# A change to a kernel

A Trainium2 kernel in Tile. Each change is traced through the code before it is run; then its result is given, and at the end why.

## The inputs

From the reference program:

~~~python
kernel_name = 'mk_seq_postln_d1_jaxref_r8_6560d0'
~~~

The reference program's inputs, by name, type and shape:

~~~text
L0_attn_x: float32 [8, 1024, 128]
L0_attn_in_proj_w: float32 [128, 772]
L0_attn_conv_w: float32 [4, 512]
L0_attn_conv_b: float32 [512]
L0_attn_norm_w: float32 [256]
L0_attn_out_proj_w: float32 [256, 128]
L0_attn_dt_bias: float32 [4]
L0_attn_A_log: float32 [4]
L0_attn_D: float32 [4]
L0_ffn_router_w: float32 [128, 14]
L0_ffn_rms_w: float32 [14, 128]
L0_ffn_w1: float32 [14, 128, 256]
L0_ffn_w2: float32 [14, 256, 128]
L0_ffn_rms_w_s: float32 [2, 128]
L0_ffn_w1_s: float32 [2, 128, 256]
L0_ffn_w2_s: float32 [2, 256, 128]
~~~

## The kernel

This version passes the check below.

~~~python
from contextlib import ExitStack, nullcontext
import concourse.bass as bass
import concourse.tile as tile
from concourse import mybir
from concourse.masks import make_identity
from concourse._compat import with_exitstack
F32 = mybir.dt.float32
F16 = mybir.dt.float16
BF = mybir.dt.bfloat16
I32 = mybir.dt.int32
U32 = mybir.dt.uint32
AF = mybir.ActivationFunctionType
ALU = mybir.AluOpType
AX = mybir.AxisListType
PSUM = bass.MemoryType.PSUM
P = 128
NCK = 8
LB = P * NCK
NE = 14
XS = 256.0
HS = 4096.0
WS = 4096.0
class Stream:
    def __init__(self, gen, n, tc=None, boost=0):
        self.gen, self.n, self.done, self.alive = gen, float(n), 0, True
        self.tc, self.boost = tc, boost
        self.knot = (0, 0.0)
        self.off = 0.0
    def at(self):
        if self.off:
            return self.off + (1.0 - self.off) * self.done / self.n
        n0, f0 = self.knot
        if self.done < n0:
            return f0 * self.done / n0
        return f0 + (1.0 - f0) * (self.done - n0) / (self.n - n0)
    def step(self):
        try:
            with self.tc.high_priority(offset=self.boost) if self.boost else nullcontext():
                next(self.gen)
            self.done += 1
        except StopIteration:
            self.alive = False
def merge(streams):
    streams = [s for s in streams if s is not None]
    while True:
        live = [s for s in streams if s.alive]
        if not live:
            return
        min(live, key=lambda s: s.at()).step()
@with_exitstack
def mamba_moe_kernel(
    ctx: ExitStack,
    tc: tile.TileContext,
    x,
    in_w,
    conv_w,
    conv_b,
    norm_w,
    out_w,
    dt_bias,
    a_log,
    d_skip,
    router_w,
    rms_w,
    w1,
    w2,
    rms_ws,
    w1s,
    w2s,
    out,
    segs=None,
    boosts=(100, 100),
    b3=100,
    fl=0.1,
    fx=0.4,
    fn=1.0,
    ex=3,
    eh=0,
    ey=0,
    offc=0.0,
    gd=True,
    m3=True,
    mt=True,
    LAG=3,
    NL=2,
    pre=(4, 6, 6),
    cs=3,
    ygb=5,
    rb=2,
    wb=10,
    off=0.5,
    spm=True,
):
    nc = tc.nc
    NB = x.shape[0]
    if segs is None:
        segs = [2] * ((NB - 2) // 2) + [1] * (2 - NB % 2) if NB > 2 else [1] * NB
    seg_lo = [sum(segs[:i]) for i in range(len(segs))]
    seg_end = [lo + n - 1 for lo, n in zip(seg_lo, segs)]
    seg_of = [i for i, n in enumerate(segs) for _ in range(n)]
    xf = x.rearrange("b l d -> (b l) d")
    of = out.rearrange("b l d -> (b l) d")
    def pool(name, bufs, **kw):
        return ctx.enter_context(tc.tile_pool(name=name, bufs=bufs, **kw))
    cp = pool("const", 1)
    sp = pool("work", 2)
    pp = pool("ps", 1, space=PSUM)
    def psk(name):
        return pp.tile([P, 512], F32, tag="k", name=name, bufs=4)
    def psu(name):
        return pp.tile([P, 512], F32, tag="u", name=name, bufs=1)
    def pst(name):
        return pp.tile([P, 512], F32, tag="t", name=name, bufs=1)
    def mm(o, l, r, start=True, stop=True):
        return nc.tensor.matmul(o, lhsT=l, rhs=r, start=start, stop=stop)
    class Order:
        cur = None
        group = []
        prev = []
    def table(kind, bi):
        ins = bi.ins
        if Order.cur != kind:
            Order.prev, Order.group, Order.cur = Order.group, [], kind
        info = mybir.DependencyInfo(mybir.DependencyClass.NoSync, mybir.DependencyReason.DATA)
        deps = Order.prev if not Order.group else Order.group[:1]
        for d in deps:
            tc.add_manual_dep(ins, d.name, info, reason="activation table order")
        Order.group.append(ins)
        return bi
    def silu(o, i, scale=1.0):
        return table("S", nc.scalar.activation(o, i, AF.Silu, scale=scale))
    def exp(o, i, scale=1.0):
        return table("E", nc.scalar.activation(o, i, AF.Exp, scale=scale))
    marks = {}
    def behind(key):
        return tc.issue_after(marks[key]) if key in marks else nullcontext()
    B = [dict() for _ in range(NB)]
    def load_x(b):
        xT = B[b]["xT"] = sp.tile([P, 2, 2, 4, P], F16, tag="xT", name=f"xT{b}", bufs=3)
        for h in range(2):
            first = b == 0 and h == 1
            xt = sp.tile([P, 512], F32, tag="cq" if first else "xt", name=f"xt{b}_{h}", bufs=3 if first else 1)
            nc.sync.dma_start(
                xt.rearrange("p (c d) -> p c d", d=P), xf[b * LB + h * 512 : b * LB + (h + 1) * 512, :].rearrange("(c p) d -> p c d", p=P)
            )
            x16 = sp.tile([P, 2, 512], F16, tag="yt" if first else "x16", name=f"x16_{b}_{h}", bufs=2 if first else 1)
            nc.scalar.activation(x16[:, 0, :], xt, AF.Copy, scale=XS)
            nc.vector.scalar_tensor_tensor(x16[:, 1, :], xt, XS, x16[:, 0, :], ALU.mult, ALU.subtract)
            marks["x"] = nc.sync.dma_start_transpose(xT[:, h].rearrange("p s c d -> p (s c) d"), x16.rearrange("p s n -> p (s n)")).ins
            yield
    wi_raw = sp.tile([P, 772], F32, tag="act", name="wi_raw", bufs=3)
    first_x = load_x(0)
    next(first_x)
    nc.sync.dma_start(wi_raw, in_w)
    next(first_x)
    ident = cp.tile([P, P], F32, name="ident")
    make_identity(nc, ident)
    cmask = sp.tile([P, P], F32, tag="cq", name="cmask", bufs=3)
    nc.gpsimd.memset(cmask, 1.0)
    nc.gpsimd.affine_select(out=cmask, in_=cmask, compare_op=ALU.is_ge, fill=0.0, base=0, pattern=[[1, P]], channel_multiplier=-1)
    tri_i = cp.tile([P, P], BF, name="tri_i")
    nc.vector.tensor_copy(tri_i, cmask)
    tri_s = cp.tile([P, P], BF, name="tri_s")
    nc.vector.tensor_tensor(tri_s, cmask, ident, ALU.subtract)
    ident_b = cp.tile([P, P], BF, name="ident_b")
    nc.vector.tensor_copy(ident_b, ident)
    negm = cp.tile([P, 4, P], BF, name="negm")
    nc.gpsimd.memset(negm, 0.0)
    nc.gpsimd.affine_select(out=negm, in_=negm, compare_op=ALU.is_ge, fill=-30000.0, base=0, pattern=[[0, 4], [1, P]], channel_multiplier=-1)
    ones = cp.tile([P, P], BF, name="ones")
    nc.vector.memset(ones, 1.0)
    def selector(name, shape, pattern, off):
        t = cp.tile(shape, BF, name=name)
        nc.gpsimd.memset(t, 0.0)
        for s in range(3):
            nc.gpsimd.affine_select(out=t, in_=t, compare_op=ALU.not_equal, fill=1.0, base=-off - 4 * s, pattern=pattern, channel_multiplier=1)
        return t
    NR = 36
    sel_i = selector("sel_i", [NR, 4, P], [[-1, 4], [0, P]], 0)
    sel_j = selector("sel_j", [NR, 4, P], [[-1, 4], [0, P]], 12)
    sel_e = selector("sel_e", [NR, 2, 2, 64], [[-2, 2], [-1, 2], [0, 64]], 24)
    wi_s = sp.tile([P, 772], F32, tag="act", name="wi_s", bufs=3)
    nc.scalar.activation(wi_s, wi_raw, AF.Copy, scale=WS)
    wi = cp.tile([P, 2, 772], F16, name="wi")
    nc.vector.tensor_copy(wi[:, 0, :], wi_s)
    nc.vector.tensor_tensor(wi[:, 1, :], wi_s, wi[:, 0, :], ALU.subtract)
    dtb = cp.tile([P, 4], F32, name="dtb")
    nc.sync.dma_start(dtb, dt_bias.partition_broadcast(P))
    alog = cp.tile([P, 4], F32, name="alog")
    nc.sync.dma_start(alog, a_log.partition_broadcast(P))
    aneg = cp.tile([P, 4], F32, name="aneg")
    exp(aneg, alog)
    nc.vector.tensor_scalar_mul(aneg, aneg, -1.0)
    cw_raw = cp.tile([P, 4, 4], F32, name="cw_raw")
    for k in range(4):
        nc.sync.dma_start(cw_raw[:, k, :], conv_w[k].rearrange("(c p) -> p c", p=P))
    cw = cp.tile([P, 4, 4], F32, name="cw")
    nc.vector.tensor_scalar_mul(cw, cw_raw, 1.0 / (XS * WS))
    cb = cp.tile([P, 4], F32, name="cb")
    nc.sync.dma_start(cb, conv_b.rearrange("(c p) -> p c", p=P))
    drow = cp.tile([P, 4], F32, name="drow")
    nc.sync.dma_start(drow, d_skip.partition_broadcast(P))
    dvec = cp.tile([P, 2], F32, name="dvec")
    for k in range(2):
        nc.vector.tensor_copy(dvec[64 * k : 64 * k + 64, :], drow[64 * k : 64 * k + 64, k:4:2])
    nw = cp.tile([P, 2], F32, name="nw")
    nc.sync.dma_start(nw, norm_w.rearrange("(c p) -> p c", p=P))
    wo = cp.tile([P, 2, P], F32, name="wo")
    nc.sync.dma_start(wo, out_w.rearrange("(c p) m -> p c m", p=P))
    for q in range(2):
        nc.vector.tensor_scalar_mul(wo[:, q, :], wo[:, q, :], nw[:, q : q + 1])
    wr_s = cp.tile([P, NE], F32, name="wr_s")
    nc.sync.dma_start(wr_s, router_w)
    nc.vector.tensor_scalar_mul(wr_s, wr_s, WS)
    wr = cp.tile([P, 2, NE], F16, name="wr")
    nc.vector.tensor_copy(wr[:, 0, :], wr_s)
    nc.vector.tensor_tensor(wr[:, 1, :], wr_s, wr[:, 0, :], ALU.subtract)
    rwr = cp.tile([P, NE + 2], F32, name="rwr")
    nc.sync.dma_start(rwr[:, 0:NE], rms_w.rearrange("e d -> d e"))
    nc.sync.dma_start(rwr[:, NE : NE + 2], rms_ws.rearrange("e d -> d e"))
    w1sh = cp.tile([P, 2, 2, 256], F16, name="w1sh")
    wdr = tc.dram_tile([NE * P, 512], F32, name="wdr")
    w2sh = cp.tile([P, 2, 2, P], F32, name="w2sh")
    nc.sync.dma_start(w2sh, w2s.rearrange("e (k p) d -> p e k d", p=P))
    rw4 = cp.tile([P, NE + 2], F32, name="rw4")
    nc.vector.tensor_scalar_mul(rw4, rwr, WS)
    def split_w1(src, ie, hi, lo):
        t = sp.tile([P, 256], F32, tag="yt", name=f"wp{ie}", bufs=2)
        nc.sync.dma_start(t, src)
        nc.scalar.activation(t, t, AF.Copy, scale=rw4[:, ie : ie + 1])
        nc.scalar.copy(hi, t)
        nc.gpsimd.tensor_tensor(lo, t, hi, ALU.subtract)
    def prep_stream():
        for e in range(2):
            split_w1(w1s[e], NE + e, w1sh[:, e, 0, :], w1sh[:, e, 1, :])
            yield
        for e in range(NE):
            w = sp.tile([P, 512], F32, tag="wt", name=f"we{e}", bufs=wb)
            wh = w[:, 0:256].bitcast(F16)
            split_w1(w1[e], e, wh[:, 0:256], wh[:, 256:512])
            nc.sync.dma_start(w[:, 256:512].rearrange("p (k d) -> p k d", d=P), w2[e].rearrange("(k p) d -> p k d", p=P))
            nc.sync.dma_start(wdr[e * P : (e + 1) * P, :], w)
            yield
    iota_i = cp.tile([P, NE], I32, name="iota_i")
    nc.gpsimd.iota(iota_i, pattern=[[1, NE]], base=0, channel_multiplier=0)
    iota_e = cp.tile([P, NE], F32, name="iota_e")
    nc.vector.tensor_copy(iota_e, iota_i)
    zrow = cp.tile([P, 256], F16, name="zrow")
    nc.gpsimd.memset(zrow, 0.0)
    slots = cp.tile([P, NB, 2, NCK], F32, name="slots")
    picks = cp.tile([P, NB, 2, NCK], F32, name="picks")
    gates = cp.tile([P, NB, 2, NCK], F32, name="gates")
    lall = cp.tile([P, 2, NCK, NE], F32, name="lall")
    mx8 = cp.tile([P, 2, NCK, 8], F32, name="mx8")
    magic = cp.tile([P, 16], I32, name="magic")
    nc.gpsimd.memset(magic, 0x5F3759DF)
    rtoks = [cp.tile([P, NCK, P], BF, name=f"rtok{i}") for i in range(1)]
    for r in rtoks:
        nc.gpsimd.memset(r, 0.0)
    xbufs, ybufs, cnts, ntls = [], [], [], []
    for i, n in enumerate(segs):
        nt = (2 * n * LB + NE * (P - 1)) // P
        xbufs.append(tc.dram_tile([nt * P, 256], F16, name=f"xbuf{i}"))
        ybufs.append(tc.dram_tile([nt * P, P], F32, name=f"ybuf{i}"))
        ntls.append(nt)
        ct = cp.tile([P, NE], F32, name=f"cnt{i}")
        nc.gpsimd.memset(ct, 0.0)
        cnts.append(ct)
    sidx = cp.tile([P, NB, 2, NCK], I32, name="sidx")
    resd = tc.dram_tile([NB * LB, P], F32, name="resd")
    def rsqrt(eng, y, a, n):
        t = sp.tile([P, 16], I32, tag="rsq_i", name="rsq_i", bufs=4)[:, 0:n]
        u = sp.tile([P, 16], F32, tag="rsq_u", name="rsq_u", bufs=4)[:, 0:n]
        nc.vector.tensor_scalar(t, a.bitcast(I32), 1, None, ALU.logical_shift_right)
        nc.vector.tensor_tensor(t, magic[:, 0:n], t, ALU.subtract)
        src = t.bitcast(F32)
        for k in range(3):
            eng.tensor_tensor(u, src, src, ALU.mult)
            eng.scalar_tensor_tensor(u, u, -0.5, a, ALU.mult, ALU.mult)
            eng.scalar_tensor_tensor(y, u, 1.5, src, ALU.add, ALU.mult)
            src = y
    tabs, scats = {}, {}
    def st1a(b):
        d = B[b]
        for _ in first_x if b == 0 else load_x(b):
            yield
        xT = d["xT"]
        if b in seg_lo:
            i = seg_lo.index(b)
            with behind("x"):
                nc.sync.dma_start(
                    xbufs[i].rearrange("(k p) d -> p k d", p=P), zrow[:, None, :].to_broadcast([P, ntls[i], 256])
                )
        yield
        pd = psk(f"pdt{b}")
        pdv = pd[:, 0:32].rearrange("p (c h) -> p c h", h=4)
        for c in range(NCK):
            for n, (i, j) in enumerate(((0, 0), (0, 1), (1, 0))):
                mm(pdv[:, c, :], xT[:, c // 4, i, c % 4, :], wi[:, j, 768:772], n == 0, n == 2)
        xd = sp.tile([P, NCK, 4], F32, tag="xd", name=f"xd{b}", bufs=2)
        nc.vector.scalar_tensor_tensor(xd, pdv, 1.0 / (XS * WS), dtb[:, None, :].to_broadcast([P, NCK, 4]), ALU.mult, ALU.add)
        d["xd"] = xd
        yield
    def soft(b):
        d = B[b]
        xd = d["xd"]
        shp = [P, NCK, 4]
        def t(n):
            return sp.tile(shp, F32, tag="sf_" + n, name=f"sf_{n}{b}", bufs=1)
        nab, u = t("nab"), t("u")
        nc.vector.scalar_tensor_tensor(nab, xd, -1.0, xd, ALU.mult, ALU.min)
        exp(u, nab)
        den, rec, s, s2, p = t("den"), t("rec"), t("s"), t("s2"), t("p")
        nc.vector.tensor_scalar_add(den, u, 2.0)
        nc.vector.reciprocal(rec, den)
        nc.vector.tensor_tensor(s, u, rec, ALU.mult)
        nc.vector.tensor_tensor(s2, s, s, ALU.mult)
        nc.vector.tensor_scalar_mul(p, s2, 1.0 / 15.0)
        for k in (13, 11, 9, 7, 5, 3):
            nc.vector.scalar_tensor_tensor(p, p, 1.0 / k, s2, ALU.add, ALU.mult)
        nc.vector.scalar_tensor_tensor(p, p, 1.0, s, ALU.add, ALU.mult)
        mpos = t("mpos")
        nc.vector.tensor_scalar_max(mpos, xd, 0.0)
        dt = sp.tile(shp, F32, tag="dt", name=f"dt{b}", bufs=2)
        nc.vector.scalar_tensor_tensor(dt, p, 2.0, mpos, ALU.mult, ALU.add)
        d["dt"] = dt
        a, r = t("a"), t("r")
        nc.vector.tensor_tensor(a, dt, aneg[:, None, :].to_broadcast(shp), ALU.mult)
        nc.vector.tensor_scalar_max(a, a, -104.0)
        a3 = sp.tile([P, 3, 32], BF, tag="a3", name=f"a3_{b}", bufs=2)
        af, rf = a.rearrange("p c h -> p (c h)"), r.rearrange("p c h -> p (c h)")
        nc.vector.tensor_copy(a3[:, 0, :], af)
        nc.vector.tensor_tensor(rf, af, a3[:, 0, :], ALU.subtract)
        nc.vector.tensor_copy(a3[:, 1, :], rf)
        nc.vector.tensor_tensor(a3[:, 2, :], rf, a3[:, 1, :], ALU.subtract)
        pc = psu(f"pcum{b}")
        for k, w in ((0, tri_i), (1, ones)):
            for n in range(3):
                mm(pc[:, k * 32 : k * 32 + 32], w, a3[:, n, :], n == 0, n == 2)
        cum, tot = (pc[:, k * 32 : k * 32 + 32].rearrange("p (c h) -> p c h", h=4) for k in range(2))
        k3 = sp.tile([P, 3, NCK, 4], F32, tag="k3", name=f"k3_{b}", bufs=1)
        nc.vector.tensor_copy(k3[:, 0], cum)
        nc.vector.tensor_scalar_mul(k3[:, 1], cum, -1.0)
        exp(k3[:, 2], cum)
        wd = t("wd")
        nc.vector.tensor_tensor(wd, tot, k3[:, 0], ALU.subtract)
        ew = sp.tile(shp, F32, tag="ew", name=f"ew{b}", bufs=2)
        exp(ew, wd)
        d["ew"] = ew
        et = sp.tile(shp, F32, tag="et", name=f"et{b}", bufs=2)
        exp(et, tot)
        d["et"] = et
        rt = rtoks[0]
        rv = rt[:, :, 0:NR].rearrange("p c (k s h) -> p s k c h", k=3, s=3)
        r3 = sp.tile([P, 3, NCK, 4], F32, tag="r3", name=f"r3_{b}", bufs=1)
        for k in range(3):
            nc.vector.tensor_copy(rv[:, 0, k], k3[:, k])
            nc.vector.tensor_tensor(r3[:, k], k3[:, k], rv[:, 0, k], ALU.subtract)
            nc.vector.tensor_copy(rv[:, 1, k], r3[:, k])
            marks["soft"] = nc.vector.tensor_tensor(rv[:, 2, k], r3[:, k], rv[:, 1, k], ALU.subtract).ins
        rT = sp.tile([P, NCK, P], BF, tag="rT", name=f"rT{b}", bufs=2)
        nc.sync.dma_start_transpose(rT, rt.rearrange("p c r -> p (c r)"))
        d["rT"] = rT
    def decay(b, c):
        d = B[b]
        rT = d["rT"]
        sg = psk(f"seg{b}_{c}")
        mm(sg, ident_b, negm.rearrange("p h i -> p (h i)"), True, False)
        mm(sg, rT[0:NR, c, :], sel_j.rearrange("p h i -> p (h i)"), False, False)
        for h in range(4):
            mm(sg[:, h * P : (h + 1) * P], sel_i[:, h, :], rT[0:NR, c, :], False, h == 3)
        dm = sp.tile([P, 4, P], F32, tag="dm", name=f"dm{b}_{c}", bufs=8)
        exp(dm.rearrange("p h i -> p (h i)"), sg)
        d.setdefault("D", {})[c] = dm
    def gate_exp(b):
        t = sp.tile([P, NCK, NE], F32, tag="gl", name=f"gl{b}", bufs=1)
        nc.vector.tensor_tensor(t, lall[:, b % 2], mx8[:, b % 2, :, 0:1].to_broadcast([P, NCK, NE]), ALU.subtract)
        exp(t, t)
        z = sp.tile([P, NCK], F32, tag="gz", name=f"gz{b}", bufs=1)
        nc.vector.tensor_reduce(z, t, AX.X, ALU.add)
        e2 = sp.tile([P, NCK], F32, tag="ge", name=f"ge{b}", bufs=1)
        nc.vector.tensor_tensor(e2, mx8[:, b % 2, :, 1], mx8[:, b % 2, :, 0], ALU.subtract)
        exp(e2, e2)
        den = sp.tile([P, NCK], F32, tag="gd", name=f"gd{b}", bufs=1)
        nc.vector.scalar_tensor_tensor(den, z, 1e-9, e2, ALU.mult, ALU.add)
        nc.vector.tensor_scalar_add(den, den, 1.0)
        nc.vector.reciprocal(gates[:, b, 0, :], den)
        nc.vector.tensor_tensor(gates[:, b, 1, :], gates[:, b, 0, :], e2, ALU.mult)
    def proj(b, h, col, name):
        xT = B[b]["xT"]
        pb = psk(name)
        for n, (i, j) in enumerate(((0, 0), (0, 1), (1, 0))):
            mm(pb, wi[:, j, col : col + P], xT[:, h, i, :, :], n == 0, n == 2)
        return pb
    def st1b(b):
        d = B[b]
        xx = [sp.tile([P, LB], F32, tag="xx", name=f"xx{b}_{q}", bufs=5) for q in range(2)]
        bc = [sp.tile([P, LB], F32, tag="bc", name=f"bc{b}_{q}", bufs=4) for q in range(2)]
        d["x"], d["bc"] = xx, bc
        for q, cv in enumerate(xx + bc):
            if b == 0 and q == 3:
                raw = sp.tile([P, 2, LB], F32, tag="eb", name=f"raw{b}_{q}", bufs=1)[:, 0, :]
            else:
                raw = sp.tile([P, LB], F32, tag="act", name=f"raw{b}_{q}", bufs=3)
            for h in range(2):
                pb = proj(b, h, 256 + q * P, f"pj{b}_{q}_{h}")
                hs = slice(h * 512, (h + 1) * 512)
                nc.scalar.activation(cv[:, hs], pb, AF.Identity, bias=cb[:, q : q + 1], scale=cw[:, 0, q : q + 1])
                nc.scalar.copy(raw[:, hs], pb)
                yield
            for k in range(1, 4):
              with behind("soft") if b < cs else nullcontext():
                nc.vector.scalar_tensor_tensor(cv[:, k:], raw[:, : LB - k], cw[:, k, q : q + 1], cv[:, k:], ALU.mult, ALU.add)
                yield
            if b:
                silu(cv, cv)
            yield
        if b == 0:
            yield
            for cv in xx + bc:
                silu(cv, cv)
            yield
    def zgate(b, h):
        sz = sp.tile([P, 2, 512], F32, tag="sz", name=f"sz{b}_{h}", bufs=1)
        for q in range(2):
            silu(sz[:, q, :], proj(b, h, q * P, f"pz{b}_{h}_{q}"), scale=1.0 / (XS * WS))
        return sz
    def ssd(b):
        d = B[b]
        xx, bc, dt, ew, et, rT = d["x"], d["bc"], d["dt"], d["ew"], d["et"], d["rT"]
        eb = sp.tile([P, 2, LB], F32, tag="eb", name=f"eb{b}", bufs=1)
        for h in range(2):
            for q in range(2):
                pb = psk(f"peb{b}_{h}_{q}")
                mm(pb, sel_e[:, q].rearrange("p a b -> p (a b)"), rT[0:NR, 4 * h : 4 * h + 4, :])
                nc.scalar.copy(eb[:, q, h * 512 : (h + 1) * 512], pb)
            yield
        S = None
        for c in range(NCK):
            if c % 4 == 1:
                sz = zgate(b, c // 4)
                yield
            cs = slice(c * P, (c + 1) * P)
            tr = pp.tile([P, 4, P], F32, tag="tr", name=f"tr{b}_{c}", bufs=1)
            for q in range(2):
                nc.tensor.transpose(tr[:, q, :], xx[q][:, cs], ident)
            nc.tensor.transpose(tr[:, 2, :], bc[0][:, cs], ident)
            mm(tr[:, 3, :], bc[0][:, cs], bc[1][:, cs])
            xd = sp.tile([P, 256], F32, tag="xdt", name=f"xdt{b}_{c}", bufs=2)
            nc.vector.tensor_tensor(
                xd.rearrange("p (h k) -> p h k", h=4),
                tr[:, 0:2, :].rearrange("p q (a k) -> p (q a) k", a=2),
                dt[:, c, :, None].to_broadcast([P, 4, 64]),
                ALU.mult,
            )
            m = sp.tile([P, 4, P], F32, tag="mm", name=f"mm{b}_{c}", bufs=2)
            marks["dve"] = nc.vector.tensor_tensor(m, d["D"][c], tr[:, 3:4, :].to_broadcast([P, 4, P]), ALU.mult).ins
            if c < NCK - 1:
                bt = sp.tile([P, P], F32, tag="bt", name=f"bt{b}_{c}", bufs=2)
                marks["act"] = nc.scalar.copy(bt, tr[:, 2, :]).ins
            yield
            py = pp.tile([P, 4, P], F32, tag="y", name=f"py{b}_{c}", bufs=1)
            for h in range(4):
                mm(py[(h % 2) * 64 : (h % 2) * 64 + 64, h // 2, :], xd[:, h * 64 : (h + 1) * 64], m[:, h, :])
            if c == 0:
                nc.vector.tensor_copy(eb[:, :, cs], py[:, 0:2, :])
            else:
                for q in range(2):
                    mm(py[:, 2 + q, :], S[:, q * P : (q + 1) * P], bc[1][:, cs])
                nc.vector.tensor_tensor(eb[:, :, cs], py[:, 2:4, :], eb[:, :, cs], ALU.mult)
                nc.vector.tensor_tensor(eb[:, :, cs], py[:, 0:2, :], eb[:, :, cs], ALU.add)
            yield
            if c < NCK - 1:
                xs = sp.tile([P, 256], F32, tag="xs", name=f"xs{b}_{c}", bufs=2)
                xi = (nc.gpsimd if b < ex else nc.vector).tensor_tensor(
                    xs.rearrange("p (h k) -> p h k", h=4),
                    xd.rearrange("p (h k) -> p h k", h=4),
                    ew[:, c, :, None].to_broadcast([P, 4, 64]),
                    ALU.mult,
                )
                if b < ex:
                    marks["pool"] = xi.ins
                pu = psu(f"pu{b}_{c}")
                mm(pu[:, 0:256], bt, xs)
                Sn = sp.tile([P, 256], F32, tag="S", name=f"S{b}_{c}", bufs=2)
                if c == 0:
                    nc.scalar.copy(Sn, pu[:, 0:256])
                else:
                    sd = sp.tile([P, 256], F32, tag="sd", name=f"sd{b}_{c}", bufs=1)
                    nc.vector.tensor_tensor(
                        sd.rearrange("p (h k) -> p h k", h=4),
                        S.rearrange("p (h k) -> p h k", h=4),
                        et[:, c, :, None].to_broadcast([P, 4, 64]),
                        ALU.mult,
                    )
                    nc.vector.tensor_tensor(Sn, pu[:, 0:256], sd, ALU.add)
                S = Sn
            yield
            if c % 4 == 3:
                hs = slice((c - 3) * P, (c + 1) * P)
                for q in range(2):
                    nc.vector.scalar_tensor_tensor(xx[q][:, hs], xx[q][:, hs], dvec[:, q : q + 1], eb[:, q, hs], ALU.mult, ALU.add)
                    (nc.gpsimd if b < ey else nc.vector).tensor_tensor(xx[q][:, hs], xx[q][:, hs], sz[:, q, :], ALU.mult)
                yield
    def load_r(b):
        r = B[b]["r"] = sp.tile([P, NCK, P], F32, tag="r", name=f"r{b}", bufs=rb)
        with behind("x"):
            marks["sp"] = nc.sync.dma_start(r, xf[b * LB : (b + 1) * LB, :].rearrange("(c p) d -> p c d", p=P)).ins
    def st3(b):
        d = B[b]
        g = d["x"]
        seg = seg_of[b]
        r = d["r"]
        st = sp.tile([P, NCK, 6], F32, tag="bn", name=f"bn{b}", bufs=2)
        mv = sp.tile([P, NCK, 2], F32, tag="mv", name=f"mv{b}", bufs=2)
        ssq = sp.tile([P, NCK], F32, tag="ssq", name=f"ssq{b}", bufs=2)
        for c in range(0, NCK, 2):
            pg = pst(f"pg{b}_{c}")
            for k in range(4):
                nc.tensor.transpose(pg[:, k * P : (k + 1) * P], g[k % 2][:, (c + k // 2) * P : (c + k // 2 + 1) * P], ident)
            for k in range(2):
                pk = pg[:, k * 256 : (k + 1) * 256]
                nc.scalar.activation(pk, pk, AF.Square, accum_out=ssq[:, c + k : c + k + 1])
            yield
        rs = sp.tile([P, NCK], F32, tag="rs", name=f"rs{b}", bufs=2)
        nc.vector.tensor_scalar(ssq, ssq, 1.0 / 256, 1e-5, ALU.mult, ALU.add)
        rsqrt(nc.vector, rs, ssq, NCK)
        yield
        for h in range(2):
            po = pst(f"po{b}_{h}")
            for k in range(4):
                c = 4 * h + k
                cs = slice(c * P, (c + 1) * P)
                for q in range(2):
                    mm(po[:, k * P : (k + 1) * P], g[q][:, cs], wo[:, q, :], q == 0, q == 1)
            for k in range(4):
                c = 4 * h + k
                nc.vector.scalar_tensor_tensor(r[:, c, :], po[:, k * P : (k + 1) * P], rs[:, c : c + 1], r[:, c, :], ALU.mult, ALU.add)
                nc.vector.bn_stats(st[:, c, :], r[:, c, :])
                marks["dve"] = nc.vector.bn_aggr(mv[:, c, :], st[:, c, :]).ins
                yield
        av = sp.tile([P, 2, NCK], F32, tag="av", name=f"av{b}", bufs=2)
        e2 = 1.1920929e-07
        nc.vector.tensor_scalar(av[:, 0, :], mv[:, :, 1], 1.0 + e2, e2 * 1e-5, ALU.mult, ALU.add)
        nc.vector.tensor_scalar_add(av[:, 1, :], mv[:, :, 1], 1e-5)
        ri = sp.tile([P, 2, NCK], F32, tag="ri", name=f"ri{b}", bufs=2)
        rsqrt(nc.vector, ri.rearrange("p a c -> p (a c)"), av.rearrange("p a c -> p (a c)"), 2 * NCK)
        sc = sp.tile([P, 3, NCK], F32, tag="sc", name=f"sc{b}", bufs=3)
        nc.vector.tensor_scalar_mul(sc[:, 0, :], ri[:, 0, :], HS)
        nc.vector.scalar_tensor_tensor(sc[:, 1, :], mv[:, :, 0], -1.0, sc[:, 0, :], ALU.mult, ALU.mult)
        nc.vector.tensor_tensor(sc[:, 2, :], av[:, 0, :], ri[:, 0, :], ALU.mult)
        nc.vector.scalar_tensor_tensor(sc[:, 2, :], sc[:, 2, :], 1.0 / HS, ri[:, 1, :], ALU.mult, ALU.mult)
        yield
        hn16 = sp.tile([P, NCK, 2, P], F16, tag="hn16", name=f"hn16_{b}", bufs=max(segs))
        hnT = sp.tile([P, NCK, 2, P], F16, tag="hnT", name=f"hnT{b}", bufs=2)
        for h in range(2):
            cs = slice(4 * h, 4 * h + 4)
            for c in range(4 * h, 4 * h + 4):
                nc.scalar.activation(r[:, c, :], r[:, c, :], AF.Identity, bias=sc[:, 1, c : c + 1], scale=sc[:, 0, c : c + 1])
            nc.scalar.copy(hn16[:, cs, 0, :], r[:, cs, :])
            (nc.gpsimd if b < eh else nc.vector).tensor_tensor(hn16[:, cs, 1, :], r[:, cs, :], hn16[:, cs, 0, :], ALU.subtract)
            nc.sync.dma_start_transpose(
                hnT[:, cs].rearrange("p c s d -> p (c s) d"), hn16[:, cs].rearrange("p c s d -> p (c s d)")
            )
            yield
        pl = pst(f"pl{b}")
        plv = pl[:, 0 : NCK * NE].rearrange("p (c e) -> p c e", e=NE)
        for c in range(NCK):
            for n, (i, j) in enumerate(((0, 0), (0, 1), (1, 0))):
                mm(plv[:, c, :], hnT[:, c, i, :], wr[:, j, :], n == 0, n == 2)
        lg = lall[:, b % 2]
        nc.vector.scalar_tensor_tensor(
            lg, plv, 1.0 / WS, sc[:, 2, :, None].to_broadcast([P, NCK, NE]), ALU.mult, ALU.mult
        )
        mi = sp.tile([P, NCK, 8], U32, tag="mi", name=f"mi{b}", bufs=2)
        for c in range(NCK):
            nc.vector.max(mx8[:, b % 2, c, :], lg[:, c, :])
            nc.vector.max_index(mi[:, c, :], mx8[:, b % 2, c, :], lg[:, c, :])
        yield
        mf = picks[:, b]
        nc.vector.tensor_copy(mf, mi[:, :, 0:2].rearrange("p c k -> p k c"))
        oh = sp.tile([P, 2, NCK, NE], BF, tag="oh", name=f"oh{b}", bufs=1)
        for k in range(2):
            nc.vector.tensor_tensor(
                oh[:, k],
                iota_e[:, None, :].to_broadcast([P, NCK, NE]),
                mf[:, k, :, None].to_broadcast([P, NCK, NE]),
                ALU.is_equal,
            )
        os_ = sp.tile([P, NCK, NE], BF, tag="os", name=f"os{b}", bufs=2)
        nc.vector.tensor_tensor(os_, oh[:, 0], oh[:, 1], ALU.add)
        pq = pst(f"pq{b}")
        n = NCK * NE
        osf = os_.rearrange("p c e -> p (c e)")
        mm(pq[:, 0:n], tri_s, osf, True, False)
        for k in range(1, NCK):
            mm(pq[:, k * NE : n], ones, osf[:, 0 : n - k * NE], False, k == NCK - 1)
        for c in range(NCK):
            mm(pq[:, n : n + NE], ones, os_[:, c, :], c == 0, c == NCK - 1)
        yield
        base = cnts[seg]
        pe = sp.tile([P, NCK, NE], F32, tag="pe", name=f"pe{b}", bufs=1)
        nc.vector.tensor_tensor(
            pe, pq[:, 0:n].rearrange("p (c e) -> p c e", e=NE), base[:, None, :].to_broadcast([P, NCK, NE]), ALU.add
        )
        nc.vector.tensor_tensor(base, base, pq[:, n : n + NE], ALU.add)
        sl = sp.tile([P, 2, NCK, NE], F32, tag="sl", name=f"sl{b}", bufs=1)
        for k in range(2):
            nc.vector.tensor_tensor(sl[:, k], oh[:, k], pe, ALU.mult)
        li = nc.vector.tensor_reduce(slots[:, b], sl, AX.X, ALU.add)
        if m3:
            marks["dve"] = li.ins
        yield
        d["hn16"] = hn16
        if b + 1 == seg_lo[seg] + segs[seg]:
            tabs[seg], tbase = seg_table(seg)
            for bb in range(seg_lo[seg], b + 1):
                li = place(bb, tbase)
            if m3:
                marks["dve"] = li.ins
            yield
            for bb in range(seg_lo[seg], b + 1):
                for c in range(NCK):
                  with behind("pool"):
                    for k in range(2):
                        sci = nc.gpsimd.indirect_dma_start(
                            out=xbufs[seg],
                            out_offset=bass.IndirectOffsetOnAxis(ap=sidx[:, bb, k, c : c + 1], axis=0),
                            in_=B[bb]["hn16"][:, c].rearrange("p s d -> p (s d)"),
                            in_offset=None,
                        )
                        tc.declare_no_dep(sci.ins, group=f"xb{seg}", reason="disjoint rows")
                        tc.add_to_no_dep_group(f"xb{seg}", sci.ins)
                        scats.setdefault(seg, []).append(sci.ins)
                    yield
        d["sh"] = (r, hnT, sc)
    def st3b(b):
        r, hnT, sc = B[b]["sh"]
        for h in range(2):
            acts = []
            for e in range(2):
                a = sp.tile([P, 2, 512], F32, tag="act", name=f"act{b}_{h}_{e}", bufs=3)
                for k in range(2):
                    pb = psk(f"ps1_{b}_{h}_{e}_{k}")
                    for n_, (i, j) in enumerate(((0, 0), (0, 1), (1, 0))):
                        mm(pb, w1sh[:, e, j, k * P : (k + 1) * P], hnT[:, 4 * h : 4 * h + 4, i, :], n_ == 0, n_ == 2)
                    silu(a[:, k, :], pb, scale=1.0 / (HS * WS))
                    yield
                acts.append(a)
            ps = psk(f"ps2_{b}_{h}")
            for c in range(4):
                for e in range(2):
                    for k in range(2):
                        mm(ps[:, c * P : (c + 1) * P], acts[e][:, k, c * P : (c + 1) * P], w2sh[:, e, k, :], e + k == 0, e + k == 2)
                yield
            for c in range(4):
                cc = 4 * h + c
                nc.vector.scalar_tensor_tensor(r[:, cc, :], r[:, cc, :], sc[:, 2, cc : cc + 1], ps[:, c * P : (c + 1) * P], ALU.mult, ALU.add)
            nc.sync.dma_start(
                resd[b * LB + h * 512 : b * LB + (h + 1) * 512, :].rearrange("(c p) d -> p c d", p=P), r[:, 4 * h : 4 * h + 4, :]
            )
            yield
    def seg_table(i):
        nt = ntls[i]
        ci = sp.tile([P, NE], I32, tag="tb_ci", name=f"tb_ci{i}", bufs=1)
        nc.vector.tensor_scalar_add(ci, cnts[i], 127.0)
        nc.vector.tensor_scalar(ci, ci, 7, None, ALU.logical_shift_right)
        ntp = sp.tile([P, NE], F32, tag="tb_ntf", name=f"tb_ntf{i}", bufs=1)
        nc.vector.tensor_copy(ntp, ci)
        one = sp.tile([P, NE], F32, tag="tb_one", name=f"tb_one{i}", bufs=1)
        nc.vector.memset(one, 1.0)
        tcp = sp.tile([P, NE], F32, tag="tb_tcum", name=f"tb_tcum{i}", bufs=1)
        nc.vector.tensor_tensor_scan(tcp, one, ntp, 0.0, ALU.mult, ALU.add)
        tbase = sp.tile([P, NE], F32, tag="tb_base", name=f"tb_base{i}", bufs=1)
        nc.vector.tensor_tensor(tbase, tcp, ntp, ALU.subtract)
        nc.vector.tensor_scalar_mul(tbase, tbase, float(P))
        ki = sp.tile([1, nt], I32, tag="tb_ki", name=f"tb_ki{i}", bufs=1)
        nc.gpsimd.iota(ki, pattern=[[1, nt]], base=0, channel_multiplier=0)
        kf = sp.tile([1, nt], F32, tag="tb_kf", name=f"tb_kf{i}", bufs=1)
        nc.vector.tensor_copy(kf, ki)
        ge = sp.tile([1, nt, NE], BF, tag="coh", name=f"tb_ge{i}", bufs=1)
        nc.vector.tensor_tensor(
            ge, kf[:, :, None].to_broadcast([1, nt, NE]), tcp[0:1, None, :].to_broadcast([1, nt, NE]), ALU.is_ge
        )
        ek = sp.tile([1, nt], F32, tag="tb_ek", name=f"tb_ek{i}", bufs=1)
        nc.vector.tensor_reduce(ek, ge, AX.X, ALU.add)
        texp = sp.tile([1, nt], I32, tag="tb_texp", name=f"tb_texp{i}", bufs=2)
        nc.vector.tensor_scalar(ek, ek, float(NE - 1), float(P), ALU.min, ALU.mult)
        nc.vector.tensor_copy(texp, ek)
        return texp, tbase
    def place(b, tbase):
        bshape = [P, 2 * NCK, NE]
        oh = sp.tile(bshape, F32, tag="coh", name=f"coh{b}", bufs=1)
        nc.vector.tensor_tensor(
            oh,
            iota_e[:, None, :].to_broadcast(bshape),
            picks[:, b].rearrange("p k c -> p (k c)")[:, :, None].to_broadcast(bshape),
            ALU.is_equal,
        )
        nc.vector.tensor_tensor(oh, oh, tbase[:, None, :].to_broadcast(bshape), ALU.mult)
        df = sp.tile([P, 2 * NCK], F32, tag="df", name=f"df{b}", bufs=1)
        nc.vector.tensor_reduce(df, oh, AX.X, ALU.add)
        return nc.vector.tensor_tensor(
            sidx[:, b].rearrange("p k c -> p (k c)"), df, slots[:, b].rearrange("p k c -> p (k c)"), ALU.add
        )
    def tiles(i, texp):
        nt, xb, yb = ntls[i], xbufs[i], ybufs[i]
        G = 4
        starts = list(range(0, nt, G))
        pre = {}
        def stage(q):
            t0 = starts[q]
            g = min(G, nt - t0)
            if t0 % (2 * G) == 0:
                n8 = min(2 * G, nt - t0)
                with tc.issue_after(pre["last"]) if "last" in pre else nullcontext():
                    pre["r"] = nc.values_load_multi_w_load_instructions(
                        texp[0:1, t0 : t0 + n8],
                        engines=[mybir.EngineType.SP],
                        min_val=0,
                        max_val=(NE - 1) * P,
                        skip_runtime_bounds_check_because="the table is built on chip and clamped to this range",
                    )[1]
            hT = sp.tile([P, 2, G * P], F16, tag="hT", name=f"hT{i}_{t0}", bufs=2)
            with behind("sp") if spm else nullcontext():
                tr_ = nc.sync.dma_start_transpose(hT[:, :, 0 : g * P], xb[t0 * P : (t0 + g) * P, :])
            info = mybir.DependencyInfo(mybir.DependencyClass.Sync, mybir.DependencyReason.DATA)
            for sci in scats[i]:
                tc.add_manual_dep(tr_.ins, sci.name, info, reason="reads the scattered rows")
            ws = []
            with tc.issue_after(tr_.ins):
                for k in range(g):
                    w = sp.tile([P, 512], F32, tag="wt", name=f"wt{i}_{t0}_{k}", bufs=wb)
                    ld = nc.sync.dma_start(w, wdr[bass.ds(pre["r"][(t0 + k) % (2 * G)], P), :])
                    ws.append(w)
            pre["last"] = ld.ins
            y = sp.tile([P, G, P], F32, tag="yt", name=f"yt{i}_{t0}", bufs=2)
            pre[q] = (g, hT, ws, y)
        def first(q, t):
            g, hT, ws, _ = pre[q]
            t0 = starts[q]
            p1 = psk(f"p1_{i}_{t0}_{t}")
            m = min(2, g - t)
            for k in range(m):
                wh = ws[t + k][:, 0:256].bitcast(F16)
                for h in range(2):
                    for n, (a, j) in enumerate(((0, 0), (0, 1), (1, 0))):
                        mm(
                            p1[:, (2 * k + h) * P : (2 * k + h + 1) * P],
                            wh[:, j * 256 + h * P : j * 256 + (h + 1) * P],
                            hT[:, a, (t + k) * P : (t + k + 1) * P],
                            n == 0,
                            n == 2,
                        )
            a = sp.tile([P, 4, P], F32, tag="ract", name=f"ra{i}_{t0}_{t}", bufs=2)
            silu(a[:, 0 : 2 * m].rearrange("p k n -> p (k n)"), p1[:, 0 : 2 * m * P], scale=1.0 / (HS * WS))
            return a
        def second(q, t, a):
            g, _, ws, y = pre[q]
            t0 = starts[q]
            tt = t0 + t
            p2 = psk(f"p2_{i}_{tt}")
            m = min(2, g - t)
            for k in range(m):
                w2t = ws[t + k][:, 256:512]
                for h in range(2):
                    mm(p2[:, k * P : (k + 1) * P], a[:, 2 * k + h, :], w2t[:, h * P : (h + 1) * P], h == 0, h == 1)
            yi = nc.scalar.copy(y[:, t : t + m, :].rearrange("p k d -> p (k d)"), p2[:, 0 : m * P])
            if mt:
                marks["act"] = yi.ins
            if t + 2 >= g:
                nc.scalar.dma_start(yb[t0 * P : (t0 + g) * P, :].rearrange("(k p) d -> p k d", p=P), y[:, 0:g, :])
        stage(0)
        prev = None
        for q, t0 in enumerate(starts):
            for t in range(0, pre[q][0], 2):
                a = first(q, t)
                yield
                if prev is not None:
                    second(*prev)
                prev = (q, t, a)
                if t == 0:
                    if q + 1 < len(starts):
                        stage(q + 1)
                yield
        second(*prev)
        yield
    def combs(i, _):
        yb = ybufs[i]
        todo = []
        def gather(b, c):
            yg = sp.tile([P, 2, P], F32, tag="yg", name=f"yg{b}_{c}", bufs=ygb)
            for j in range(2):
              with behind("pool"):
                nc.gpsimd.indirect_dma_start(
                    out=yg[:, j, :], out_offset=None, in_=yb, in_offset=bass.IndirectOffsetOnAxis(ap=sidx[:, b, j, c : c + 1], axis=0)
                )
            return yg
        def add(b, c, yg, q, st, mv):
            k = c % 4
            with behind("dve"):
                for j in range(2):
                    nc.vector.scalar_tensor_tensor(q[:, k, :], yg[:, j, :], gates[:, b, j, c : c + 1], q[:, k, :], ALU.mult, ALU.add)
                nc.vector.bn_stats(st[:, k, :], q[:, k, :])
                nc.vector.bn_aggr(mv[:, k, :], st[:, k, :])
        def scales(b, h, mv):
            sc = sp.tile([P, 3, 4], F32, tag="csc", name=f"csc{b}_{h}", bufs=2)
            with behind("dve"):
                nc.vector.tensor_scalar_add(sc[:, 0, :], mv[:, :, 1], 1e-5)
                rsqrt(nc.vector, sc[:, 1, :], sc[:, 0, :], 4)
                nc.vector.scalar_tensor_tensor(sc[:, 2, :], mv[:, :, 0], -1.0, sc[:, 1, :], ALU.mult, ALU.mult)
            return sc
        def norm(b, h, q, sc):
            tok = slice(b * LB + h * 512, b * LB + (h + 1) * 512)
            with behind("act"):
                for k in range(4):
                    nc.scalar.activation(q[:, k, :], q[:, k, :], AF.Identity, bias=sc[:, 2, k : k + 1], scale=sc[:, 1, k : k + 1])
                nc.scalar.dma_start(of[tok, :].rearrange("(c p) d -> p c d", p=P), q)
        pend = {}
        n = 0
        for b in range(seg_lo[i], seg_lo[i] + segs[i]):
            for c in range(NCK):
                h = c // 4
                if c % 4 == 0:
                    q = sp.tile([P, 4, P], F32, tag="cq", name=f"cq{b}_{h}", bufs=3)
                    nc.sync.dma_start(q, resd[b * LB + h * 512 : b * LB + (h + 1) * 512, :].rearrange("(c p) d -> p c d", p=P))
                    st = sp.tile([P, 4, 6], F32, tag="cbn", name=f"cbn{b}_{h}", bufs=2)
                    mv = sp.tile([P, 4, 2], F32, tag="cmv", name=f"cmv{b}_{h}", bufs=2)
                yg = gather(b, c)
                pend.setdefault(n + LAG, []).append((add, (b, c, yg, q, st, mv)))
                if c % 4 == 3:
                    pend.setdefault(n + LAG, []).append((scales, (b, h, mv)))
                    pend.setdefault(n + LAG + NL, []).append((norm, (b, h, q)))
                for f, a in pend.pop(n, []):
                    r_ = f(*a, *((sc,) if f is norm else ()))
                    if f is scales:
                        sc = r_
                n += 1
                yield
        while pend:
            for f, a in pend.pop(n, []):
                r_ = f(*a, *((sc,) if f is norm else ()))
                if f is scales:
                    sc = r_
            n += 1
            yield
    def S_(f, b, n, boost=0):
        return Stream(f(b), n, tc, boost) if 0 <= b < NB else None
    arr = [lo + n + 1 for lo, n in zip(seg_lo, segs)] + [NB + 2, NB + 3]
    work = {}
    for i, n in enumerate(segs):
        work.setdefault(arr[i], []).append((tiles, i, 2 * (-(-ntls[i] // 2)) + 1, arr[i + 1]))
        work.setdefault(arr[i + 1], []).append((combs, i, NCK * n + 6, arr[i + 2]))
    back = []
    prep = prep_stream()
    def run(gen, n):
        for _ in range(n):
            if next(gen, gen) is gen:
                return
            yield
    for s in range(-2, NB + 3):
        if 0 <= s - 1 < NB:
            load_r(s - 1)
        if 0 <= s + 1 < NB and s != 0:
            soft(s + 1)
        if 0 < s < NB:
            for c in range(NCK):
                decay(s, c)
        if 0 <= s - 2 < NB and not (gd and s == NB):
            if gd and s == NB + 1:
                gate_exp(s - 3)
            gate_exp(s - 2)
        st3s = S_(st3, s - 1, 20 + (0 if s - 1 not in seg_end else NCK * segs[seg_of[s - 1]]), b3 if s == NB else boosts[1])
        if st3s is not None:
            st3s.knot = (20, (fl if s == NB else fx) if s - 1 in seg_end else fn)
            if st3s.n == 20:
                st3s.n = 20.001
        streams = [S_(ssd, s, 38, boosts[0]), S_(st1b, s + 1, 24), S_(st1a, s + 2, 5), st3s, S_(st3b, s - 2, 18)]
        if -1 <= s < len(pre) - 1:
            streams.append(Stream(run(prep, pre[s + 1]), pre[s + 1]))
        back += [[f(i, tabs[i]), left, end, "t", off] if f is tiles else [f(i, tabs[i]), left, end, "c"] for f, i, left, end in work.get(s, [])]
        for p in back:
            n = -(-p[1] // (p[2] - s))
            p[1] -= n
            streams.append(Stream(run(p[0], n), n))
            if len(p) == 5:
                streams[-1].off = p.pop()
            if s == NB and p[3] == "c":
                streams[-1].off = offc
        if s == -1:
            first = streams[1].gen
            for _ in range(24):
                next(first)
            if NB > 1:
                for _ in streams[2].gen:
                    pass
                soft(1)
            for c in range(NCK):
                decay(0, c)
            for _ in first:
                pass
            streams = streams[3:]
        merge(streams)
        back = [p for p in back if p[1] > 0]
_INS = [
    "L0_attn_x",
    "L0_attn_in_proj_w",
    "L0_attn_conv_w",
    "L0_attn_conv_b",
    "L0_attn_norm_w",
    "L0_attn_out_proj_w",
    "L0_attn_dt_bias",
    "L0_attn_A_log",
    "L0_attn_D",
    "L0_ffn_router_w",
    "L0_ffn_rms_w",
    "L0_ffn_w1",
    "L0_ffn_w2",
    "L0_ffn_rms_w_s",
    "L0_ffn_w1_s",
    "L0_ffn_w2_s",
]
def kernel(**inputs):
    import numpy as np
    import concourse.bacc as bacc
    from concourse.bass_utils import run_bass_kernel_spmd
    nc = bacc.Bacc("TRN2", target_bir_lowering=False, num_devices=1)
    arrays, args = {}, []
    for name in _INS:
        a = np.ascontiguousarray(inputs[name])
        arrays[f"in_{name}_dram"] = a
        args.append(nc.dram_tensor(f"in_{name}_dram", a.shape, mybir.dt.from_np(a.dtype), kind="ExternalInput").ap())
    shape = inputs["L0_attn_x"].shape
    args.append(nc.dram_tensor("out_0_dram", shape, F32, kind="ExternalOutput").ap())
    with tile.TileContext(nc) as tc:
        mamba_moe_kernel(tc, *args)
    r = run_bass_kernel_spmd(nc, [arrays], core_ids=[0])
    return r.results[0]["out_0_dram"]
~~~

## The check

Each version is built for the chip and then run in the instruction-level simulator with its race detector on. The run must end, and the outputs must be finite and agree with the reference within bounds. A version can fail by a data race, a semaphore race, a deadlock, NaN or inf, wrong values, a read of memory that it has not written, or a refusal by the build. The simulator fills memory that was never written with NaN and refuses most reads of bytes that still belong to an earlier tile. Tile gives a tile its slot at its first write; tiles of one tag take their slots in the order in which the code first writes them, while other ready work may be reordered; a deadlock over slots is found when the kernel is built.

## Change 1, to the kernel above

~~~diff
--- before.py
+++ after.py
@@ -219,7 +219,8 @@
     nc.sync.dma_start(rwr[:, 0:NE], rms_w.rearrange("e d -> d e"))
     nc.sync.dma_start(rwr[:, NE : NE + 2], rms_ws.rearrange("e d -> d e"))
     w1sh = cp.tile([P, 2, 2, 256], F16, name="w1sh")
-    wdr = tc.dram_tile([NE * P, 512], F32, name="wdr")
+    wr1 = cp.tile([P, NE, 512], F16, name="wr1")
+    wr2 = cp.tile([P, NE, 256], F32, name="wr2")
     w2sh = cp.tile([P, 2, 2, P], F32, name="w2sh")
     nc.sync.dma_start(w2sh, w2s.rearrange("e (k p) d -> p e k d", p=P))
     rw4 = cp.tile([P, NE + 2], F32, name="rw4")
@@ -235,11 +236,8 @@
             split_w1(w1s[e], NE + e, w1sh[:, e, 0, :], w1sh[:, e, 1, :])
             yield
         for e in range(NE):
-            w = sp.tile([P, 512], F32, tag="wt", name=f"we{e}", bufs=wb)
-            wh = w[:, 0:256].bitcast(F16)
-            split_w1(w1[e], e, wh[:, 0:256], wh[:, 256:512])
-            nc.sync.dma_start(w[:, 256:512].rearrange("p (k d) -> p k d", d=P), w2[e].rearrange("(k p) d -> p k d", p=P))
-            nc.sync.dma_start(wdr[e * P : (e + 1) * P, :], w)
+            split_w1(w1[e], e, wr1[:, e, 0:256], wr1[:, e, 256:512])
+            nc.sync.dma_start(wr2[:, e, :].rearrange("p (k d) -> p k d", d=P), w2[e].rearrange("(k p) d -> p k d", p=P))
             yield
     iota_i = cp.tile([P, NE], I32, name="iota_i")
     nc.gpsimd.iota(iota_i, pattern=[[1, NE]], base=0, channel_multiplier=0)
@@ -369,7 +367,7 @@
         mm(sg, rT[0:NR, c, :], sel_j.rearrange("p h i -> p (h i)"), False, False)
         for h in range(4):
             mm(sg[:, h * P : (h + 1) * P], sel_i[:, h, :], rT[0:NR, c, :], False, h == 3)
-        dm = sp.tile([P, 4, P], F32, tag="dm", name=f"dm{b}_{c}", bufs=8)
+        dm = sp.tile([P, 4, P], F32, tag="dm", name=f"dm{b}_{c}", bufs=4)
         exp(dm.rearrange("p h i -> p (h i)"), sg)
         d.setdefault("D", {})[c] = dm
     def gate_exp(b):
@@ -685,7 +683,7 @@
         ek = sp.tile([1, nt], F32, tag="tb_ek", name=f"tb_ek{i}", bufs=1)
         nc.vector.tensor_reduce(ek, ge, AX.X, ALU.add)
         texp = sp.tile([1, nt], I32, tag="tb_texp", name=f"tb_texp{i}", bufs=2)
-        nc.vector.tensor_scalar(ek, ek, float(NE - 1), float(P), ALU.min, ALU.mult)
+        nc.vector.tensor_scalar(ek, ek, float(NE - 1), None, ALU.min)
         nc.vector.tensor_copy(texp, ek)
         return texp, tbase
     def place(b, tbase):
@@ -713,12 +711,12 @@
             g = min(G, nt - t0)
             if t0 % (2 * G) == 0:
                 n8 = min(2 * G, nt - t0)
-                with tc.issue_after(pre["last"]) if "last" in pre else nullcontext():
+                if True:
                     pre["r"] = nc.values_load_multi_w_load_instructions(
                         texp[0:1, t0 : t0 + n8],
-                        engines=[mybir.EngineType.SP],
+                        engines=[mybir.EngineType.PE],
                         min_val=0,
-                        max_val=(NE - 1) * P,
+                        max_val=NE - 1,
                         skip_runtime_bounds_check_because="the table is built on chip and clamped to this range",
                     )[1]
             hT = sp.tile([P, 2, G * P], F16, tag="hT", name=f"hT{i}_{t0}", bufs=2)
@@ -727,13 +725,7 @@
             info = mybir.DependencyInfo(mybir.DependencyClass.Sync, mybir.DependencyReason.DATA)
             for sci in scats[i]:
                 tc.add_manual_dep(tr_.ins, sci.name, info, reason="reads the scattered rows")
-            ws = []
-            with tc.issue_after(tr_.ins):
-                for k in range(g):
-                    w = sp.tile([P, 512], F32, tag="wt", name=f"wt{i}_{t0}_{k}", bufs=wb)
-                    ld = nc.sync.dma_start(w, wdr[bass.ds(pre["r"][(t0 + k) % (2 * G)], P), :])
-                    ws.append(w)
-            pre["last"] = ld.ins
+            ws = [pre["r"][(t0 + k) % (2 * G)] for k in range(g)]
             y = sp.tile([P, G, P], F32, tag="yt", name=f"yt{i}_{t0}", bufs=2)
             pre[q] = (g, hT, ws, y)
         def first(q, t):
@@ -742,12 +734,12 @@
             p1 = psk(f"p1_{i}_{t0}_{t}")
             m = min(2, g - t)
             for k in range(m):
-                wh = ws[t + k][:, 0:256].bitcast(F16)
+                ex_ = ws[t + k]
                 for h in range(2):
                     for n, (a, j) in enumerate(((0, 0), (0, 1), (1, 0))):
                         mm(
                             p1[:, (2 * k + h) * P : (2 * k + h + 1) * P],
-                            wh[:, j * 256 + h * P : j * 256 + (h + 1) * P],
+                            wr1[:, bass.ds(ex_, 1), j * 256 + h * P : j * 256 + (h + 1) * P].rearrange("p e n -> p (e n)"),
                             hT[:, a, (t + k) * P : (t + k + 1) * P],
                             n == 0,
                             n == 2,
@@ -762,7 +754,7 @@
             p2 = psk(f"p2_{i}_{tt}")
             m = min(2, g - t)
             for k in range(m):
-                w2t = ws[t + k][:, 256:512]
+                w2t = wr2[:, bass.ds(ws[t + k], 1), :].rearrange("p e n -> p (e n)")
                 for h in range(2):
                     mm(p2[:, k * P : (k + 1) * P], a[:, 2 * k + h, :], w2t[:, h * P : (h + 1) * P], h == 0, h == 1)
             yi = nc.scalar.copy(y[:, t : t + m, :].rearrange("p k d -> p (k d)"), p2[:, 0 : m * P])
~~~

### Trace

Step 1. The hunks, in order.
- Hunk 1: `wdr` (DRAM) goes; `wr1` [128, 14, 512] F16 and `wr2` [128, 14, 256] F32 become resident constants.
- Hunk 2: the prep stream writes `wr1` and `wr2` directly. The staging tile of tag "wt" and the DRAM store go.
- Hunk 3: tag "dm" goes from 8 slots to 4.
- Hunk 4: `texp` holds an expert number, no longer a row offset.
- Hunk 5: the registers load on PE instead of SP, with bound `NE - 1`, and the `issue_after` is removed.
- Hunk 6: the weight loads and the second user of "wt" go; `ws` becomes a list of register values.
- Hunks 7 and 8: matmul operands are sliced by register from `wr1` and `wr2`.

Step 2. Space, per partition. `wr1` adds 14·512·2 = 14336 bytes and `wr2` adds 14·256·4 = 14336, so 28672 in all. Tag "wt" loses both users: 10·512·4 = 20480. Tag "dm" loses 4·(4·128·4) = 8192. The saving is 28672, so the net is zero bytes. The total equals that of the passing version.

Step 3. Who writes `wr1` and `wr2` before use? `split_w1(w1[e], e, wr1[:, e, 0:256], wr1[:, e, 256:512])` writes hi through ScalarE and lo through GpSimd, both in SBUF. The DMA fills all 256 columns of `wr2[:, e, :]`. The prep count is `pre=(4, 6, 6)`, 16 steps, matching 2 shared plus 14 routed experts. They run at s = -1, 0, 1. The first `tiles` starts at `arr[0]` = n+1, at least 2. All 14 rows are traced before the first read.

Step 4. Index values. `ek` is clamped to at most 13 and copied to I32. `bass.ds(ex_, 1)` on dim 1 spans rows 0 to 13, inside the tile. The step stays along the free dimension, with partitions still in dim 0, as the Trainium skill requires. hi sits at columns 0:256 and lo at 256:512, matching `j * 256 + h * P`. The `wr2` slice at `h * P` matches the (k p) layout loaded. F16 with F16 and F32 with F32 operands are unchanged.

Step 5. Does `pre["r"]` get overwritten too early? Each `stage` copies its values into `ws`, so stage 2's reload replaces only the list, leaving stage 1's `ws` bound to its own values. How the builder allocates those PE registers is not printed. In traced order, at most about 16 values are live.

Step 6. The removed `issue_after(pre["last"])` ordered an SP register load behind SP weight DMAs. Those DMAs no longer exist, and the loads now belong to the PE stream. The dependency of the transposes on `scats[i]` remains.

Step 7. Tag "dm" with 4 slots, steady state first. At the top of iteration s, `decay(s, c)` runs for c = 0..7. Each exp first-writes one dm tile. The tile's release needs `tensor_tensor(m, d["D"][c], tr[:, 3:4, :]...)` in `ssd(s)`. Exps 0..3 take the four slots; exp 4 waits for m0, and exp 7 for m3.

Every silu in the streams comes after the whole E group: on a change of kind, `Order.prev` receives the group and the first silu gets an edge from each of its members. Do m0..m3 need a silu of that iteration? At s ≥ 1, `xx` and `bc` of block s were silu'd in an earlier iteration, and `sz` is consumed only at the end of c = 3, after m3. sg4..sg7 hold all four "k" slots until their exps. m0 needs no k slot, so exp 4 then frees one, and the two `peb` tiles of h = 0 pass through it in turn. py0 can then drain, and m1 to m3 proceed. No cycle is found here.

Step 8. The startup case, s = -1. This path is separate:
`for _ in range(24): next(first)`, then `soft(1)`, then `for c in range(NCK): decay(0, c)`, then `for _ in first: pass`.
How far has `st1b(0)` gone after 24 steps? Each q yields 2 (halves) + 3 (taps) + 1 = 6, and four q give 24. It therefore stops at the last yield inside the loop. Since `if b: silu(cv, cv)` skips b = 0, no silu of block 0 has been traced. The remaining part, `if b == 0: yield; for cv in xx + bc: silu(cv, cv)`, is traced only after all eight `decay(0, c)`.

Step 9. The edges there. Until then only exps have been through `table`: `aneg`, soft(0), soft(1) and decay(0). No `zgate`, `st3b` or `tiles` silu exists yet. `Order.cur` is "E" with the eight dm exps in its group. At the first `silu(xx[0])`, `Order.prev` becomes that group, and `deps = Order.prev if not Order.group` adds an edge from every member, exps 4..7 included. Later silus depend on this first one. Both kinds run on ScalarE, a strict FIFO by the Trainium skill, so the NoSync edge fixes the queue order: exp 7 before the first silu.

Step 10. Slots in that path. dm0..dm3 fill the 4 slots. exp 4 needs dm0 released, which needs m0 of `ssd(0)`, the only reader of `d["D"][0]`. m0 reads `tr[:, 3]`, written by `mm(tr[:, 3, :], bc[0][:, cs], bc[1][:, cs])`, where `bc` must first be through `silu(cv, cv)`, a read-after-write on the same tile. The silu waits for exp 4. The loop is exp 4 → m0 → tr(0) → silu(bc) → exp 4.

Step 11. Could some order escape? m0 cannot run on the pre-silu `bc`, since `ssd(0)` is traced later and reads the written tile. dm first writes go in code order, so no other release frees a slot; block 0 is the tag's first user. With 8 slots all eight exps finish without m0, which is why the former count worked. The cycle does not depend on the data or on NB.

Step 12. Ranking. The cycle is certain on every schedule and arises when slots are assigned, during the build. The register-indexed PE operands are the main other novelty, and no printed line shows them refused. The forecast is a deadlock over the dm slots at startup.

Verdict before the run: it deadlocks (chance of passing: 4 in 100).

### Result

The version deadlocked.

~~~text
DeadlockException: Deadlock detected!
Tile tb_one1_4502 (needed by I-4503, InstMemset from kernel.py::669) is waiting for a slot of tag 'tb_one' of pool 'work' (bufs=1); all of that tag's slots are held by tb_one0_2298.
Tile tb_ki2_7094 (needed by I-7095, InstIota from kernel.py::676) is waiting for a slot of tag 'tb_ki' of pool 'work' (bufs=1); all of that tag's slots are held by tb_ki1_4509.
Tile tb_kf1_4511 (needed by I-4512, InstTensorCopy from kernel.py::678) is waiting for a slot of tag 'tb_kf' of pool 'work' (bufs=1); all of that tag's slots are held by tb_kf0_2307.
Tile dm0_4_531 (needed by I-532, InstActivation from kernel.py::133) is waiting for a slot of tag 'dm' of pool 'work' (bufs=4); all of that tag's slots are held by dm0_0_495, dm0_1_504, dm0_2_513, dm0_3_522.
Tile peb0_0_0_587 (needed by I-588, InstMatmult from kernel.py::115) is waiting for a slot of tag 'k' of pool 'ps' (bufs=4); all of that tag's slots are held by seg0_4_524, seg0_5_533, seg0_6_542, seg0_7_551.
Tile xT3_1145 (needed by I-1151, InstDmaTransposeAnt from kernel.py::149) is waiting for a slot of tag 'xT' of pool 'work' (bufs=3); all of that tag's slots are held by xT0_65, xT1_382, xT2_604.
Tile xt4_0_1898 (needed by I-1899, InstDMACopy from kernel.py::143) is waiting for a slot of tag 'xt' of pool 'work' (bufs=1); all of that tag's slots are held by xt3_1_1264.
Tile x16_3_1_1266 (needed by I-1267, InstActivation from kernel.py::147) is waiting for a slot of tag 'x16' of pool 'work' (bufs=1); all of that tag's slots are held by x16_3_0_1148.
If the tiles on a line above must be live at the same time, raise bufs= for their tag or give some of them another tag.
  line 927, in kernel: with tile.TileContext(nc) as tc:
~~~

## Trying a fix

Steps 8 to 10 found it: dm0_4 waits for one of 4 dm slots, held by dm0_0 to dm0_3, and seg0_4 to seg0_7 block peb0_0_0. The repair tried here is to trace block 0's silus before decay(0, c); restoring 8 slots would spend 8192 more bytes.

~~~diff
--- before.py
+++ after.py
@@ -888,8 +888,8 @@
                     pass
                 soft(1)
+            for _ in first:
+                pass
             for c in range(NCK):
                 decay(0, c)
-            for _ in first:
-                pass
             streams = streams[3:]
         merge(streams)
~~~

The silus of block 0 now wait only for earlier exps, so m0 to m3 can release dm slots before the next silu, as in step 7. Space stays the same. A dm cycle through the peb tiles or later streams remains possible. The deadlock may also have hidden a fault in the PE register loads, which no longer have an issue_after limiting how many are live. Passing is more likely than not. Chance of passing: 66 in 100.

The patched version passed the check.

The pass confirms that tracing block 0's silus first cures the deadlock with 4 dm slots, in the build and the simulator; it was not run on a chip. All of the change is kept. What changes is the startup order: `decay(0, c)`'s exps now come after those silus instead of before them. The other place is `bufs=8` on "dm", which takes 8192 more bytes per partition; no run here shows whether they fit without a saving elsewhere. No run tested the register-indexed hunks alone.

## Why change 1 failed

The rule comes from the code plus Tile's slot rule: once all of a tag's slots are held, its next tile waits until an earlier one is released, so an ordering edge must not put the input of that releasing read behind the waiting write. `deps = Order.prev if not Order.group` adds such an edge for block 0. The line also stands in the passing kernel, where eight slots let all eight exps finish without m0.

On a chip. The build stops while the instructions are being ordered, so no program exists and nothing reaches a chip.

The trace in hindsight. Steps 8 to 10 decided it, and they hold.

Step 7's steady state with four slots was not reached by the first build, which stopped over block 0. The patched version keeps four slots in every iteration and passes, which bears the step out for the check's input. Step 2's balance of space held too: the patched version fits without any further saving.

Steps 5 and 12 left register allocation and the register-indexed PE operands open as unprinted builder behaviour; the patched version keeps those lines, which settles them for the build and the simulator.

To carry over. When a change cuts a tag's slots, count the tiles first-written before the last use of the first one. If they outnumber the slots, check whether any dependency, an added ordering edge included, makes that use or its inputs wait for a write beyond the slot count, with startup code traced separately.
